# A change to a kernel

A Trainium2 kernel in Tile. Each change is traced through the code before it is run; then its result is given, and at the end why.

## The inputs

From the reference program:

~~~python
kernel_name = 'mk_gps_d4_gnn_r8_0fbc34'
~~~

The reference program's inputs, by name, type and shape:

~~~text
x: float32 [1250, 512]
src: int32 [20000]
dst: int32 [20000]
L0_gnn_W: float32 [512, 512]
L0_gnn_b: float32 [512]
L0_mix_ln1_g: float32 [2, 512]
L0_mix_ln1_b: float32 [2, 512]
L0_mix_ln2_g: float32 [2, 512]
L0_mix_ln2_b: float32 [2, 512]
L0_mix_Wq: float32 [2, 512, 512]
L0_mix_bq: float32 [2, 512]
L0_mix_Wk: float32 [2, 512, 512]
L0_mix_bk: float32 [2, 512]
L0_mix_Wv: float32 [2, 512, 512]
L0_mix_bv: float32 [2, 512]
L0_mix_Wo: float32 [2, 512, 512]
L0_mix_bo: float32 [2, 512]
L0_mix_proj: float32 [2, 256, 64]
L0_mix_W1: float32 [2, 512, 2048]
L0_mix_b1: float32 [2, 2048]
L0_mix_W2: float32 [2, 2048, 512]
L0_mix_b2: float32 [2, 512]
L0_ffn_gate_w: float32 [8, 512]
L0_ffn_w1: float32 [8, 512, 128]
L0_ffn_b1: float32 [8, 128]
L0_ffn_w2: float32 [8, 128, 512]
L0_ffn_b2: float32 [8, 512]
L0_ffn_sw1: float32 [512, 512]
L0_ffn_sb1: float32 [512]
L0_ffn_sw2: float32 [512, 512]
L0_ffn_sb2: float32 [512]
L1_gnn_W_l: float32 [512, 512]
L1_gnn_b_l: float32 [512]
L1_gnn_W_r: float32 [512, 512]
L1_gnn_gamma: float32 [512]
L1_gnn_beta: float32 [512]
L1_mix_norm_w: float32 [1, 1, 512]
L1_mix_w_qkv: float32 [512, 1536]
L1_mix_mem_kv: float32 [2, 8, 64, 8]
L1_mix_w_out: float32 [512, 512]
L1_mix_b_out: float32 [512]
L1_mix_out_norm_w: float32 [1, 1, 512]
L1_ffn_gw1: float32 [512, 256]
L1_ffn_gb1: float32 [256]
L1_ffn_gw2: float32 [256, 8]
L1_ffn_gb2: float32 [8]
L1_ffn_we1: float32 [8, 512, 1024]
L1_ffn_be1: float32 [8, 1024]
L1_ffn_we2: float32 [8, 1024, 512]
L1_ffn_be2: float32 [8, 512]
L2_gnn_W1: float32 [512, 512]
L2_gnn_b1: float32 [512]
L2_gnn_W2: float32 [512, 512]
L2_gnn_b2: float32 [512]
L2_mix_Wqkv: float32 [1536, 512]
L2_mix_Wout: float32 [512, 512]
L2_mix_bout: float32 [512]
L2_ffn_gate_w: float32 [512, 8]
L2_ffn_w1: float32 [8, 512, 256]
L2_ffn_w2: float32 [8, 256, 256]
L2_ffn_w3: float32 [8, 256, 512]
L2_ffn_n1: float32 [8, 256]
L2_ffn_n2: float32 [8, 256]
L3_gnn_W: float32 [512, 512]
L3_gnn_b: float32 [512]
L3_mix_W_v: float32 [512, 512]
L3_mix_W_theta: float32 [512, 512]
L3_ffn_gate_w: float32 [8, 512]
L3_ffn_w1: float32 [8, 512, 256]
L3_ffn_b1: float32 [8, 256]
L3_ffn_w2: float32 [8, 256, 512]
L3_ffn_b2: float32 [8, 512]
~~~

## The kernel

This version passes the check below. Parts that the changes do not touch are left out, as marked.

~~~python
from contextlib import ExitStack
import concourse.bass as bass
import concourse.tile as tile
from concourse import mybir
from concourse._compat import with_exitstack
from concourse.masks import make_identity
F32 = mybir.dt.float32
F16 = mybir.dt.float16
BF16 = mybir.dt.bfloat16
I32 = mybir.dt.int32
AF = mybir.ActivationFunctionType
OP = mybir.AluOpType
AX = mybir.AxisListType
T = 1250
D = 512
P = 128
NT, TP = 10, 125
NC = D // P
CH = [(0, 500), (500, 500), (1000, 250)]
H, C = 8, 64
E = 8
NB = 256
NE = 20000
EC = NE // TP
NMEM = 8
SL = 128
# ... lines 27 to 32 stand in the diff
    ("L0_ffn_b1", 8), ("L0_ffn_sb1", 4),
    ("L1_gnn_b_l", 4), ("L1_gnn_gamma", 4), ("L1_gnn_beta", 4),
    ("L1_mix_norm_w", 4), ("L1_ffn_gb1", 2), ("L1_ffn_be1", 64),
    ("L2_gnn_b1", 4), ("L2_ffn_n1", 16), ("L2_ffn_n2", 16), ("L3_ffn_b1", 16),
# ... lines 37 to 43 left out
def gps_d4_kernel(ctx: ExitStack, tc: tile.TileContext, a: dict, out: bass.AP):
# ... lines 45 to 49 left out
    wpool = ctx.enter_context(tc.tile_pool(name="wpool", bufs=3))
    dram = ctx.enter_context(tc.tile_pool(name="dram", bufs=1, space=bass.MemoryType.DRAM))
# ... lines 52 to 75 left out
    nc.gpsimd.iota(rev, pattern=[[0, NT], [-1, E]], base=E, channel_multiplier=0,
# ... lines 77 to 80 left out
    nc.gpsimd.affine_select(tri, onesh, pattern=[[1, TP]], base=-1, channel_multiplier=-1,
                            compare_op=OP.is_ge, fill=0.0)
    upto = const.tile([TP, E, E], F32, name="upto")
    nc.gpsimd.affine_select(upto, ones[:TP, :E * E].rearrange("p (a b) -> p a b", b=E),
                            pattern=[[1, E], [-1, E]], base=0, channel_multiplier=0,
                            compare_op=OP.is_ge, fill=0.0)
    def whole(name, shape, dt, pattern, base=0, mult=0):
        t = const.tile(shape, dt, name=name)
        nc.gpsimd.iota(t, pattern=pattern, base=base, channel_multiplier=mult,
# ... lines 90 to 93 left out
    for k in range(2):
        nc.gpsimd.iota(tokid[:, 0, k, :], pattern=[[1, NT]], base=0, channel_multiplier=0,
                       allow_small_or_imprecise_dtypes=True)
        nc.gpsimd.iota(tokid[:, 1, k, :], pattern=[[0, NT]], base=0, channel_multiplier=1,
                       allow_small_or_imprecise_dtypes=True)
    ks = const.tile([TP, 15], F32, name="ks")
    loadi = const.tile([1, NLOAD], F32, name="loadi")
    for o, pattern, base in ((ks[:, 0:10], [[SL, 10]], 0), (ks[:, 10:15], [[2 * SL, 5]], SL),
                             (loadi[:, :NPAIR], [[2, NPAIR]], 0),
                             (loadi[:, NPAIR:], [[1, NLOAD - NPAIR]], 2 * NPAIR)):
        nc.gpsimd.iota(o, pattern=pattern, base=base, channel_multiplier=0,
# ... lines 105 to 115 left out
    def bank():
        return psum.tile([P, 512], F32, tag="ps", name="ps")
# ... lines 118 to 132 left out
    def fea(c):
        return slice(c * P, (c + 1) * P)
    def mm(o, pairs):
        n = len(pairs)
        for i, (l, r) in enumerate(pairs):
            nc.tensor.matmul(o, l, r, start=(i == 0), stop=(i == n - 1))
    def transposed(src):
        ps = bank()
        for c in range(NC):
            nc.tensor.transpose(ps[:, tok(c)], src[:, fea(c)], ident[:TP, :TP])
        return ps[:, :NC * TP].rearrange("p (c t) -> p c t", t=TP)
    def ln_stats(src):
# ... lines 145 to 150 left out
        nc.scalar.activation(rstd, mv[:, :, 1], AF.Sqrt, bias=eps5[:TP])
# ... lines 152 to 156 left out
    def ln_one(o, src, t):
# ... lines 158 to 161 left out
        nc.scalar.activation(mv[:, 2:3], mv[:, 1:2], AF.Sqrt, bias=eps5[:TP])
# ... lines 163 to 186 left out
    def ln_rows(pool, rows, then):
        xT = trn(pool, "xnT")
        for t in range(NT):
# ... lines 190 to 193 left out
            nc.scalar.activation(mv[:, 2:3], mv[:, 1:2], AF.Sqrt, bias=eps5[:TP])
# ... lines 195 to 205 left out
        nc.vector.tensor_tensor(dst, ps, dst, op=OP.add)
# ... lines 207 to 210 left out
    def top2(sc):
        r = []
        for i in range(2):
# ... lines 214 to 218 left out
            first = S.small.tile([TP, NT], F32, tag="first", name="first")
            nc.vector.tensor_reduce(first, eq, AX.X, OP.max)
            oh = S.small.tile([TP, NT, E], F32, tag=f"oh{i}", name=f"oh{i}")
            nc.vector.tensor_tensor(oh, rev, bc(first, E), op=OP.is_equal)
# ... lines 223 to 228 left out
    def softmax8(lg):
        m = S.small.tile([TP, NT], F32, tag="sm", name="sm")
        nc.vector.tensor_reduce(m, lg, AX.X, OP.max)
        s = S.small.tile([TP, NT, E], F32, tag="sc", name="sc")
        nc.vector.tensor_tensor(s, lg, bc(m, E), op=OP.subtract)
# ... lines 234 to 236 left out
        nc.vector.tensor_tensor(s, s, bc(m, E), op=OP.mult)
        return s
    def combine(m1, oh1, m2, oh2, soft):
        w1 = S.small.tile([TP, NT], F32, tag="w1", name="w1")
        w2 = S.small.tile([TP, NT], F32, tag="w2", name="w2")
        if soft:
            nc.vector.tensor_tensor(w2, m2, m1, op=OP.subtract)
            nc.scalar.activation(w2, w2, AF.Exp)
            nc.vector.tensor_scalar(w1, w2, 1.0, None, op0=OP.add)
            nc.vector.reciprocal(w1, w1)
            nc.vector.tensor_tensor(w2, w2, w1, op=OP.mult)
        else:
# ... lines 249 to 252 left out
            nc.vector.tensor_tensor(w1, m1, s, op=OP.mult)
            nc.vector.tensor_tensor(w2, m2, s, op=OP.mult)
        comb = S.small.tile([TP, NT, E], F32, tag="comb", name="comb")
        nc.vector.tensor_tensor(comb, oh1, bc(w1, E), op=OP.mult)
        c2 = S.small.tile([TP, NT, E], F32, tag="c2", name="c2")
        nc.vector.tensor_tensor(c2, oh2, bc(w2, E), op=OP.mult)
        nc.vector.tensor_tensor(comb, comb, c2, op=OP.add)
        return comb, w1, w2
    def place(tmp, n_, oh1, oh2, w1, w2):
        def sm(name, shape, dt=F32):
            return (S.small if name in ("r_idx", "r_w", "r_exi") else tmp).tile(shape, dt, tag=name, name=name, bufs=1)
        v = nc.vector
        m = sm("r_m", [TP, NT + 1, E], BF16)
        v.tensor_tensor(m[:, :NT, :], oh1, oh2, op=OP.add)
        v.memset(m[:, NT, :], 0.0)
        ps = bank()
# ... lines 269 to 273 left out
        rank = sm("r_rank", [TP, NT + 1, E])
        v.tensor_copy(rank, ps[:TP, :w].rearrange("p (t e) -> p t e", e=E))
        le = sm("r_le", [TP, E, 15])
        v.tensor_tensor(le, ks[:, None, :].to_broadcast([TP, E, 15]), bc(rank[:, NT, :], 15), op=OP.is_lt)
        n = sm("r_n", [TP, 2, E])
# ... lines 279 to 281 left out
        pm = sm("r_pm", [TP, 2, E, E])
        for k in range(2):
            v.tensor_tensor(pm[:, k, :, :], upto, n[:, k:k + 1, :].to_broadcast([TP, E, E]), op=OP.mult)
        end = sm("r_end", [TP, 2, E])
        v.tensor_reduce(end, pm, AX.X, OP.add)
        base = sm("r_base", [TP, 1])
        v.tensor_scalar(base, end[:, 1, E - 1:E], 2.0, 2.0 * NPAIR, op0=OP.mult, op1=OP.max)
        th = sm("r_th", [1, 2, E])
        v.tensor_scalar(th[:, 0, :], end[:1, 0, :], base[:1, :], None, op0=OP.add)
        v.tensor_scalar(th[:, 1, :], end[:1, 1, :], 2.0, None, op0=OP.mult)
        le2 = sm("r_le2", [1, NLOAD, 2 * E])
        v.tensor_tensor(le2, bc(loadi, 2 * E), th.rearrange("p k e -> p (k e)")[:, None, :]
                        .to_broadcast([1, NLOAD, 2 * E]), op=OP.is_ge)
        ex = sm("r_ex", [1, NLOAD])
        v.tensor_reduce(ex, le2, AX.X, OP.add)
# ... lines 297 to 304 stand in the diff
        v.tensor_scalar(q[:, 1, :], n[:, 1, :], 2.0 * SL, None, op0=OP.mult)
        v.tensor_tensor(q[:, 2, :], end[:, 0, :], n[:, 0, :], op=OP.subtract)
        v.scalar_tensor_tensor(q[:, 2, :], end[:, 1, :], -2.0, q[:, 2, :], op0=OP.mult, op1=OP.add)
        v.tensor_scalar(q[:, 2, :], q[:, 2, :], base, float(SL), op0=OP.add, op1=OP.mult)
        def q_(k):
            return q[:, k:k + 1, :].to_broadcast([TP, NT, E])
        single = sm("r_single", [TP, NT, E])
        v.tensor_tensor(single, rank[:, :NT, :], q_(1), op=OP.is_ge)
        v.tensor_tensor(single, single, q_(2), op=OP.mult)
        slot = sm("r_slot", [TP, NT, E])
        v.tensor_tensor(slot, rank[:, :NT, :], q_(0), op=OP.add)
        v.tensor_tensor(slot, slot, single, op=OP.add)
        own = sm("r_own", [TP, 2, NT, E])
        v.tensor_tensor(own[:, 0], oh1, slot, op=OP.mult)
        v.tensor_tensor(own[:, 1], oh2, slot, op=OP.mult)
        slf = sm("r_slf", [TP, 2, NT])
# ... lines 321 to 323 left out
        ln = sm("r_ln", [TP, 2 * NT], I32)
        v.tensor_scalar(ln, sl, SL - 1, None, op0=OP.bitwise_and)
        ti = sm("r_ti", [TP, 2 * NT], I32)
        v.tensor_scalar(ti, sl, 7, None, op0=OP.logical_shift_right)
        lnh = sm("r_lnh", [TP, 2, 2 * NT], BF16)
        v.tensor_copy(lnh[:, 0, :], ln)
        v.tensor_copy(lnh[:, 1, :], ti)
        ohl = sm("r_ohl", [TP, 2 * NT, SL], BF16)
        v.tensor_tensor(ohl, bc(lnh[:, 0, :], SL), lanes[:, None, :].to_broadcast([TP, 2 * NT, SL]), op=OP.is_equal)
        oht = sm("r_oht", [TP, 3, 2 * NT, NTI], BF16)
        v.tensor_tensor(oht[:, 0], bc(lnh[:, 1, :], NTI), lanes[:, None, :NTI].to_broadcast([TP, 2 * NT, NTI]),
                        op=OP.is_equal)
        for k in range(2):
            v.tensor_tensor(oht[:, 1 + k], oht[:, 0], bc(tokid[:, k].rearrange("p k t -> p (k t)"), NTI), op=OP.mult)
        ps = bank()
        mm(ps[:, :2 * NTI].rearrange("p (k i) -> p k i", k=2), [(ohl[:, j, :], oht[:, 1:, j, :]) for j in range(2 * NT)])
        got = sm("r_got", [SL, 2, NTI])
        v.tensor_copy(got, ps[:, :2 * NTI].rearrange("p (k i) -> p k i", k=2))
        idf = sm("r_idf", [SL, NTI])
        v.scalar_tensor_tensor(idf, got[:, 0, :], float(TP), got[:, 1, :], op0=OP.mult, op1=OP.add)
        idx = sm("r_idx", [SL, NTI], I32)
        v.tensor_copy(idx, idf)
        def weights():
            rest = sm("r_rest", [TP, 2, NT])
            v.tensor_copy(rest[:, 0, :], w1)
            v.tensor_copy(rest[:, 1, :], w2)
            piece = sm("r_piece", [TP, 3, 2, NT], BF16)
# ... lines 351 to 354 left out
            ohw = sm("r_ohw", [TP, 3, 2 * NT, NTI], BF16)
            for k in range(3):
                v.tensor_tensor(ohw[:, k], oht[:, 0], bc(piece[:, k].rearrange("p k t -> p (k t)"), NTI), op=OP.mult)
            ps = bank()
            mm(ps[:, :3 * NTI].rearrange("p (k i) -> p k i", k=3),
               [(ohl[:, j, :], ohw[:, :, j, :]) for j in range(2 * NT)])
            w = sm("r_w", [SL, NTI])
# ... lines 362 to 375 stand in the diff
            w = self.weights(e, len(self.got))
            xg = []
            for t in tiles:
                g = self.pool.tile([SL, D], F32, tag="xg", name="xg", bufs=self.bufs)
                nc.gpsimd.indirect_dma_start(g, None, self.rows,
                                             bass.IndirectOffsetOnAxis(ap=self.idx[:, t:t + 1], axis=0))
                xg.append(g)
            self.got.append((tiles, w, xg))
# ... lines 384 to 393 stand in the diff
            ps = bank()
            for c in range(NC):
# ... lines 396 to 408 stand in the diff
                                         bass.IndirectOffsetOnAxis(ap=slots[n][:, k * NT + t:k * NT + t + 1], axis=0))
            nc.vector.tensor_tensor(x[:, t, :], x[:, t, :], y, op=OP.add)
    def gate_logits(xT, gw, kc=NC):
        ps = bank()
# ... lines 413 to 420 left out
        def tile(self, xT, t):
            mm(self.ps[:TP, t * E:(t + 1) * E], [(xT[:, c, tok(t)], self.gw[:, c, :]) for c in range(self.kc)])
# ... lines 423 to 445 left out
    def ffn_unit(pool, xT, w1, w2, act, b1, finish):
        for c0, cn in CH:
            hT = pool.tile([P, NC, 500], F32, tag="hT", name="hT", bufs=2)
            for f in range(NC):
                ps = bank()
                mm(ps[:, :cn], [(w1[:, c, fea(f)], xT[:, c, c0:c0 + cn]) for c in range(NC)])
                nc.scalar.activation(hT[:, f, :cn], ps[:, :cn], act, bias=b1(f))
            for t, o in tiles_of(c0, cn):
                finish(t, hT, slice(o, o + TP), w2)
    def plain_finish(dst):
        def f(t, hT, at, w2):
            ps = bank()
            mm(ps[:TP, :], [(hT[:, k, at], w2[:, k, :]) for k in range(NC)])
# ... lines 459 to 468 left out
    adj = dram.tile([T * T + P, 1], F32, name="adj")
    class Graph:
        def __init__(self, pool, first, x):
            self.pool = pool
            self.next = 0
            nc.vector.tensor_scalar(first, x[:, 7:, :].rearrange("p t d -> p (t d)")[:, :T], 3e38, 0.0,
                                    op0=OP.is_gt, op1=OP.is_lt)
# ... lines 476 to 481 stand in the diff
            pool = self.pool
            with tc.tile_pool(name="edges", bufs=1) as ep:
                half = EC // 2
                ei = ep.tile([half, 2, 2, TP], I32, name="ei")
                for k, n in enumerate(("src", "dst")):
                    nc.sync.dma_start(ei[:, k, :, :], a[n].rearrange("(p c e) -> p c e", c=2, e=TP))
                kf = ep.tile([half, 2, TP], F32, name="kf")
                nc.vector.tensor_scalar(kf, ei[:, 0], float(T), None, op0=OP.mult)
                nc.vector.tensor_tensor(kf, kf, ei[:, 1], op=OP.add)
                self.keys = dram.tile([EC, TP], F32, name="keys")
                nc.sync.dma_start(self.keys.rearrange("(p c) e -> p (c e)", c=2), kf.rearrange("p c e -> p (c e)"))
                self.key = pool.tile([TP, EC], F32, name="key")
                ps = bank()
                for c in range(2):
                    nc.tensor.transpose(ps[:TP, c * half:(c + 1) * half], kf[:, c, :], ident[:half, :half])
                nc.vector.tensor_copy(self.key.rearrange("p (h c) -> p c h", c=2),
                                      ps[:TP, :EC].rearrange("p (c h) -> p c h", c=2))
            self.waste = pool.tile([TP, 1], F32, name="waste")
            nc.gpsimd.iota(self.waste, pattern=[[0, 1]], base=T * T, channel_multiplier=1,
                           allow_small_or_imprecise_dtypes=True)
            self.off = pool.tile([TP, EC], F32, name="off")
            nc.vector.tensor_scalar(self.off, self.key, self.waste, None, op0=OP.subtract)
            self.mask = pool.tile([TP, TP], F32, name="mask")
            nc.gpsimd.affine_select(self.mask, ones[:TP, :TP], pattern=[[1, TP]], base=0,
                                    channel_multiplier=-1, compare_op=OP.is_ge, fill=128.0)
            no = self.pool.tile([TP, TP], F32, name="no")
            nc.vector.tensor_scalar(no, z[:, :TP], 3e38, 0.0, op0=OP.is_gt, op1=OP.is_lt)
            nc.vector.tensor_tensor(self.mask, self.mask, no, op=OP.add)
        def add(self):
# ... lines 511 to 525 left out
            m = pool.tile([TP, EG], F32, tag="first", name="first", bufs=2)
# ... lines 527 to 555 left out
    def inv_sqrt_deg(deg):
        r = S.small.tile([TP, NT], F32, tag="dis", name="dis")
        nc.scalar.activation(r, deg, AF.Sqrt, bias=ones[:TP, 0:1])
# ... lines 559 to 561 left out
        ps = bank()
        mm(ps[:TP, :], [(AT[:, s, tok(d)], src[:, s, :]) for s in range(NT)])
        return ps[:TP, :]
    def gained(xT, t, ps, gb):
        g, b, k = gb
        for c in range(NC):
            if c % 2:
                nc.scalar.activation(xT[:, c, tok(t)], ps[:, c, :], AF.Identity, bias=col(b, k + c), scale=col(g, k + c))
# ... lines 570 to 572 left out
    def l0_front(pool, x0, xn, hs):
# ... lines 574 to 577 left out
        before = None
        for t in range(NT + 1):
            if t < NT:
                mv = ln_one(xn[:, t, :], x0, t)
                r = S.small.tile([TP, 2], F32, tag="r2", name="r2", bufs=4)
                nc.vector.tensor_tensor(r[:, 0:1], mv[:, 2:3], mv[:, 2:3], op=OP.mult)
                nc.scalar.activation(r[:, 1:2], mv[:, 1:2], AF.Sqrt, bias=eps5[:TP], scale=r[:, 0:1])
# ... lines 585 to 598 left out
    def l0_gnn(hs, xn):
# ... lines 600 to 602 left out
        for t in range(NT):
# ... lines 604 to 606 left out
            nc.scalar.activation(u, u, AF.Relu, scale=dis[:, t:t + 1])
# ... lines 608 to 611 left out
    def l0_attention(pool, i, xm, yT=None, aside=lambda: None):
# ... lines 613 to 619 left out
        def proj_T(w, c, c0, cn, o, b):
            ps = bank()
            mm(ps[:, :cn], [(w[:, k, fea(c)], yT[:, k, c0:c0 + cn]) for k in range(NC)])
            nc.vector.tensor_scalar(o, ps[:, :cn], col(b, 4 * i + c), NORM, op0=OP.add, op1=OP.mult)
        with tc.tile_pool(name=f"kv{i}", bufs=1) as kp:
# ... lines 625 to 655 left out
            def dashes(kT, low, t0):
                ex = kp.tile([TP, 2, 2, NB], F32, tag="ex", name="ex", bufs=7)
                ps = [bank() for _ in range(2)]
# ... lines 659 to 662 left out
                for j in range(2):
                    nc.vector.tensor_reduce(low[:, j, t0:t0 + 2], ps[j][:TP, :].rearrange("p (u m) -> p u m", u=2),
                                            AX.X, OP.max, negate=True)
                    for u in range(2):
                        nc.scalar.activation(ex[:, j, u, :], ps[j][:TP, u * NB:(u + 1) * NB], AF.Exp,
                                             bias=low[:, j, t0 + u:t0 + u + 1])
                return ex
            def weighted(c, low, half):
# ... lines 671 to 684 left out
                for j in range(2):
                    nc.scalar.activation(f[:, j, :], f[:, j, :], AF.Exp, bias=ng[:, j:j + 1], scale=-1.0)
# ... lines 687 to 690 left out
            class Context:
                def __init__(self, c, vw, ex):
                    self.c, self.vw, self.ex = c, vw, ex
                    self.ps = [bank() for _ in range(2)]
                def step(self, k):
                    for u in range(2):
                        t = 2 * k + u
                        for j in range(2):
                            nc.tensor.matmul(self.ps[j][:C + 1, :NB], self.vw[j][:, t, :], self.ex[k][:, j, u, :],
                                             start=(t == 0), stop=(t == NT - 1))
                def end(self):
# ... lines 702 to 715 left out
            for c in range(NC):
                low = S.small.tile([TP, 2, NT], F32, tag="low", name="low")
                ex = []
                for k in range(NT // 2):
                    ex.append(dashes(kT, low, 2 * k))
# ... lines 721 to 734 left out
        with tc.tile_pool(name=f"q{i}", bufs=1) as qp:
# ... lines 736 to 799 left out
    def l0_mlp(pool, i, xm):
        yT = ln_T(pool, xm, ("L0_mix_ln2_g", "L0_mix_ln2_b", 4 * i))
        add_row(xm, row_bc(a["L0_mix_b2"][i]), nc.vector)
        with tc.tile_pool(name=f"mlp{i}", bufs=1) as mp:
            for u in range(4):
                w1 = load_w(a["L0_mix_W1"][i][:, u * D:(u + 1) * D])
                w2 = load_w(a["L0_mix_W2"][i][u * D:(u + 1) * D, :])
                ffn_unit(mp, yT, w1, w2, AF.Gelu, lambda f: col("L0_mix_b1", 16 * i + 4 * u + f),
                         plain_finish(xm))
    def layer0_mixers():
# ... lines 810 to 812 left out
        with tc.tile_pool(name="l0a", bufs=1) as pool:
            xn = nat(pool, "xn")
            hs = nat(pool, "hs")
            with tc.tile_pool(name="l0n", bufs=1) as lp:
# ... lines 817 to 838 left out
    def layer0_ffn():
        with tc.tile_pool(name="l0b", bufs=1) as pool:
# ... lines 841 to 850 left out
            comb, _, _ = combine(*top2(softmax8(lg)), soft=False)
            add_row(x, row_bc(a["L0_ffn_sb2"]))
            add_expert_bias(comb, a["L0_ffn_b2"])
            for g in range(2):
                w1 = wpool.tile([P, NC, D], F32, tag="w", name="w")
                for e in range(4):
                    nc.sync.dma_start(w1[:, :, fea(e)], a["L0_ffn_w1"][4 * g + e].rearrange("(c p) f -> p c f", p=P))
                w2 = load_w(a["L0_ffn_w2"][4 * g:4 * g + 4].rearrange("e f h -> (e f) h"))
                def finish(t, hT, at, w2):
                    for e in range(4):
                        ps = bank()
                        mm(ps[:TP, :], [(hT[:, e, at], w2[:, e, :])])
                        add_scaled(ps, comb, 4 * g + e, t)
                ffn_unit(pool, xT, w1, w2, AF.Relu, lambda f: col("L0_ffn_b1", 4 * g + f), finish)
            ffn_unit(pool, xT, load_w(a["L0_ffn_sw1"]), load_w(a["L0_ffn_sw2"]), AF.Relu,
                     lambda f: col("L0_ffn_sb1", f), plain_finish(x))
    class LinearAttention:
        def __init__(self, pool, xT, scale, rs=None, mem=None):
            self.xT, self.scale, self.rs, self.mem = xT, scale, rs, mem
            self.mix = pool.tile([P, NC, D], F32, tag="mix", name="mix")
        def q_start(self, pool, t, wq):
# ... lines 872 to 880 left out
            else:
                nc.scalar.activation(q, q, AF.Exp, scale=self.rs[:, t:t + 1])
# ... lines 883 to 892 left out
        def out(self, pool, wq, use):
            before = None
            for t in range(NT + 1):
                q = self.q_start(pool, t, wq) if t < NT else None
                if before is not None:
                    use(t - 1, self.q_end(pool, before))
# ... lines 899 to 906 left out
        def v_mem(self):
# ... lines 908 to 910 left out
            for c in range(NC):
                nc.tensor.transpose(ps[:NMEM, fea(c)], mvT[:, c, :], ident)
            self.mv = S.small.tile([NMEM, D], F32, tag="mvn", name="mvn", bufs=1)
            nc.scalar.copy(self.mv, ps[:NMEM, :])
        def k_start(self, kp, c, wk, row):
            nk = T if self.mem is None else T + NMEM
            kT = kp.tile([P, T + NMEM], F32, tag="kT", name="kT", bufs=2)
            for c0, cn in CH:
                ps = bank()
                mm(ps[:, :cn], [(wk[:, k, fea(c)], self.xT[:, k, c0:c0 + cn]) for k in range(NC)])
# ... lines 921 to 928 left out
            nc.scalar.activation(kT[:, :nk], kT[:, :nk], AF.Exp, bias=m[:, 0:1], accum_out=m[:, 1:2])
            nc.vector.reciprocal(m[:, 1:2], m[:, 1:2])
            if self.scale != 1.0:
                nc.vector.tensor_scalar(m[:, 1:2], m[:, 1:2], self.scale, None, op0=OP.mult)
            return kT, m
        def k_end(self, kp, c, kT, m, v, wo):
            kn = kp.tile([TP, NT, P], F32, tag="kn", name="kn", bufs=1)
            for t0 in range(0, NT, 4):
                k = min(4, NT - t0)
                ps = bank()
                for j in range(k):
                    nc.tensor.transpose(ps[:TP, fea(j)], kT[:, tok(t0 + j)], ident)
                copy(kn[:, t0:t0 + k, :], ps[:TP, :k * P].rearrange("p (t d) -> p t d", d=P))
            pairs = [(v[:, t, fea(c)], kn[:, t, :]) for t in range(NT)]
            if self.mem is not None:
# ... lines 944 to 947 left out
                pairs.append((self.mv[:, fea(c)], km))
# ... lines 949 to 958 left out
        def keys(self, kp, wk, row, v, wo):
            last = None
            for c in range(NC):
                k = self.k_start(kp, c, wk, row)
                if c:
                    self.k_end(kp, c - 1, *last, v, wo)
                last = k
            self.k_end(kp, NC - 1, *last, v, wo)
    SQD = 512.0 ** 0.5
    def layer1_mixers():
        scales = dram.tile([T, 1], F32, name="scales")
        with tc.tile_pool(name="l1x", bufs=1) as pool:
# ... lines 971 to 984 left out
            for t in range(NT):
                mv = ln_one(xn[:, t, :], x, t)
                n = S.small.tile([TP, 1], F32, tag="norm", name="norm", bufs=3)
                nc.scalar.activation(n, mv[:, 1:2], AF.Sqrt, scale=float(D))
# ... lines 989 to 996 left out
            with tc.tile_pool(name="l1k", bufs=1) as kp:
# ... lines 998 to 1003 left out
            for f in range(NC):
                for c0, cn in CH:
                    ps = bank()
                    mm(ps[:, :cn], [(xn[:, s, fea(f)], AT[:, s, c0:c0 + cn]) for s in range(NT)])
                    nc.vector.tensor_tensor(mT[:, f, c0:c0 + cn], ps[:, :cn], inv_in[:, c0:c0 + cn], op=OP.mult)
            hT = pool.tile([P, NC, T], F32, tag="n1", name="hT")
            for f in range(NC):
                st = S.small.tile([P, 5, 6], F32, tag="bst", name="bst")
                for c0, cn in CH:
                    ps = bank()
                    mm(ps[:, :cn], [(wr[:, c, fea(f)], xnT[:, c, c0:c0 + cn]) for c in range(NC)]
                       + [(wl[:, c, fea(f)], mT[:, c, c0:c0 + cn]) for c in range(NC)])
                    nc.scalar.activation(hT[:, f, c0:c0 + cn], ps[:, :cn], AF.Identity, bias=col("L1_gnn_b_l", f))
                    for k in range(c0 // 250, (c0 + cn) // 250):
                        nc.vector.bn_stats(st[:, k, :], hT[:, f, k * 250:(k + 1) * 250])
# ... lines 1019 to 1021 left out
                nc.scalar.activation(g[:, 0:1], mv[:, 1:2], AF.Sqrt, bias=eps5)
# ... lines 1023 to 1026 left out
                nc.scalar.activation(hT[:, f, :], hT[:, f, :], AF.Relu, bias=g[:, 1:2], scale=g[:, 0:1])
# ... lines 1028 to 1030 left out
            def turned_back(t):
                ps = bank()
                for c in range(NC):
                    nc.tensor.transpose(ps[:TP, fea(c)], hT[:, c, tok(t)], ident)
                add_to(x[:, t, :], ps[:TP, :])
            def use(t, rows):
                y = op.tile([TP, D], F32, tag="y", name="y", bufs=3)
                nc.vector.tensor_tensor(y, rows, b[:TP, :], op=OP.add)
                z = S.small.tile([TP, D], F32, tag="z", name="z")
                n = S.small.tile([TP, 1], F32, tag="norm", name="norm", bufs=3)
                nc.scalar.activation(z, y, AF.Square, accum_out=n)
                nc.scalar.activation(n, n, AF.Sqrt)
                nc.vector.tensor_scalar(n, n, 1e-12, None, op0=OP.max)
                nc.vector.reciprocal(n, n)
                nc.vector.scalar_tensor_tensor(y, y, n, ow[:TP, :], op0=OP.mult, op1=OP.mult)
                nc.gpsimd.tensor_tensor(x[:, t, :], x[:, t, :], y, op=OP.add)
                turned_back(t)
            with tc.tile_pool(name="l1o", bufs=1) as op:
                att.out(op, wq, use)
    def layer1_ffn():
        KH = 8
        rows = dram.tile([T, D], F32, name="rows1")
        with tc.tile_pool(name="l1o", bufs=1) as op:
            c0 = COL["L1_ffn_be1"]
            late = []
            def weights(e, n):
# ... lines 1057 to 1061 left out
                b1 = op.tile([P, KH], F32, tag="b1", name="b1", bufs=3)
                nc.sync.dma_start(b1, a["cols"][:, bass.ds(e * KH + c0, KH)])
# ... lines 1064 to 1066 left out
                return w[0:2], b1, w[2:4]
            with tc.tile_pool(name="l1b", bufs=1) as pool:
# ... lines 1069 to 1072 left out
                def then(xT, t):
                    for q0, cn in CH:
                        if q0 + cn != (t + 1) * TP:
                            continue
                        for f in range(2):
                            ps = bank()
                            mm(ps[:, :cn], [(w[:, c, fea(f)], xT[:, c, q0:q0 + cn]) for c in range(NC)])
                            nc.scalar.activation(gT[:, f, q0:q0 + cn], ps[:, :cn], AF.Relu, bias=col("L1_ffn_gb1", f))
                        for t, _ in tiles_of(q0, cn):
# ... lines 1082 to 1087 left out
                idx, exi, slot_weights = place(pool, 0, oh1, oh2, cw1, cw2)
                experts = Experts(op, rows, idx, exi, weights, ahead=1, bufs=5)
                experts.start()
                wsl = slot_weights()
# ... lines 1092 to 1109 stand in the diff
            xnT = trn(pool, "xnT")
            wv, wk = (load_w(a["L2_mix_Wqkv"][:, k * D:(k + 1) * D]) for k in (2, 1))
            wo = load_w(a["L2_mix_Wout"])
# ... lines 1113 to 1119 stand in the diff
            row = S.small.tile([P, D], F32, tag="bias", name="bias", bufs=1)
            r1, r2 = row_bc(a["L2_mix_bout"]), row_bc(a["L2_gnn_b2"])
            nc.gpsimd.tensor_tensor(row, r1, r2, op=OP.add)
            add_row(x, row)
            wq = load_w(a["L2_mix_Wqkv"][:, :D])
            w1, w2 = load_w(a["L2_gnn_W1"]), load_w(a["L2_gnn_W2"])
            with tc.tile_pool(name="l2k", bufs=1) as kp:
                att.keys(kp, wk, None, v, wo)
            with tc.tile_pool(name="l2o", bufs=1) as op:
                att.out(op, wq, lambda t, rows: add_to(x[:, t, :], rows))
            sT = pool.tile([P, NC, T], F32, tag="n2", name="sT")
            for f in range(NC):
                for c0, cn in CH:
                    ps = bank()
                    mm(ps[:, :cn], [(xn[:, s, fea(f)], AT[:, s, c0:c0 + cn]) for s in range(NT)])
                    nc.vector.tensor_tensor(sT[:, f, c0:c0 + cn], ps[:, :cn], xnT[:, f, c0:c0 + cn], op=OP.add)
            with tc.tile_pool(name="l2g", bufs=1) as gp:
                ffn_unit(gp, sT, w1, w2, AF.Relu, lambda f: col("L2_gnn_b1", f), plain_finish(x))
    def rsqrt(pool, v, tag):
# ... lines 1139 to 1141 left out
        nc.vector.tensor_scalar(h.bitcast(I32), v.bitcast(I32), 1, None, op0=OP.logical_shift_right)
        nc.vector.tensor_scalar(r.bitcast(I32), h.bitcast(I32), -1.0, float(0x5f3759df), op0=OP.mult, op1=OP.add)
        for _ in range(3):
            nc.vector.tensor_tensor(h, r, r, op=OP.mult)
            nc.vector.tensor_tensor(h, h, v, op=OP.mult)
            nc.vector.tensor_scalar(h, h, -0.5, 1.5, op0=OP.mult, op1=OP.add)
            nc.vector.tensor_tensor(r, r, h, op=OP.mult)
# ... lines 1149 to 1156 stand in the diff
                n = op.tile([P, 2], F32, tag=tag, name=tag, bufs=4)
                nc.sync.dma_start(n, a["cols"][:, bass.ds(e * 2 + COL[name], 2)])
                return n
            class Half:
# ... lines 1161 to 1168 left out
            def weights1(e, n):
                w1 = half1().rearrange("p (c n) -> p c n", c=NC)
                nc.sync.dma_start(w1, a["L2_ffn_w1"][bass.ds(e, 1), :, :].rearrange("o (c p) h -> p (o c) h", p=P))
                return w1
            with tc.tile_pool(name="l2b", bufs=1) as pool:
# ... lines 1174 to 1177 left out
                idx, exi, slot_weights = place(pool, 1, oh1, oh2, cw1, cw2)
                experts = Experts(op, rows, idx, exi, weights1)
                experts.start()
                wsl = slot_weights()
            with tc.tile_pool(name="l2e", bufs=1) as pool:
                def expert(i):
                    return nc.sync.value_load(exi[0:1, i:i + 1], min_val=0, max_val=E - 1)
                def square(h, ss):
                    z = pool.tile([SL, DH], F32, tag="z", name="z", bufs=2)
                    nc.scalar.activation(z, h, AF.Square, accum_out=ss)
                def turned(h, r, o, n):
                    ps = bank()
                    for j in range(n):
                        nc.vector.tensor_scalar(h[:, o + j, :], h[:, o + j, :], r[:, o + j:o + j + 1], None, op0=OP.mult)
                        for k in range(2):
                            nc.tensor.transpose(ps[:, (k * n + j) * SL:(k * n + j + 1) * SL], h[:, o + j, fea(k)], ident)
                    return ps[:, :2 * n * SL].rearrange("p (k s) -> p k s", k=2)
# ... lines 1195 to 1200 stand in the diff
                    def first(self, source):
                        self.h1 = pool.tile([SL, GT, DH], F32, tag="h1", name="h1", bufs=2)
                        ss = pool.tile([SL, GT], F32, tag="s1", name="s1", bufs=2)
                        self.at, o = [], 0
                        for _ in self.loads:
                            tiles, w1, xg = next(source)
                            n = len(tiles)
                            xgT = by_feature(pool, xg)
                            ps = bank()
                            for j in range(n):
                                mm(ps[:, j * DH:(j + 1) * DH], [(xgT[:, c, j * SL:(j + 1) * SL], w1[:, c, :]) for c in range(NC)])
                            nc.scalar.activation(self.h1[:, o:o + n, :], ps[:, :n * DH].rearrange("p (j d) -> p j d", d=DH),
                                                 AF.Gelu)
                            for j in range(o, o + n):
# ... lines 1215 to 1221 stand in the diff
                        ss = pool.tile([SL, GT], F32, tag="s2", name="s2", bufs=2)
                        for i, (o, tiles) in zip(self.loads, self.at):
                            n = len(tiles)
                            e = expert(i)
                            w2 = op.tile([P, 2, DH], F32, tag="w2", name="w2", bufs=4)
                            nc.sync.dma_start(w2, a["L2_ffn_w2"][bass.ds(e, 1), :, :].rearrange("o (c p) h -> p (o c) h", p=P))
                            n1 = cols_of(e, "L2_ffn_n1", "n1")
                            pt = turned(self.h1, self.r1, o, n)
                            for k in range(2):
                                nc.vector.tensor_scalar(self.h1T[:, k, o * SL:(o + n) * SL], pt[:, k, :], n1[:, k:k + 1], None,
                                                        op0=OP.mult)
                            ps = bank()
                            for j in range(n):
                                mm(ps[:, j * DH:(j + 1) * DH],
                                   [(self.h1T[:, k, (o + j) * SL:(o + j + 1) * SL], w2[:, k, :]) for k in range(2)])
                            nc.scalar.activation(self.h2[:, o:o + n, :], ps[:, :n * DH].rearrange("p (j d) -> p j d", d=DH),
# ... lines 1238 to 1244 stand in the diff
                            e = expert(i)
                            w3 = half3().rearrange("p (c n) -> p c n", c=2)
                            nc.sync.dma_start(w3, a["L2_ffn_w3"][bass.ds(e, 1), :, :].rearrange("o (c p) h -> p (o c) h", p=P))
                            n2 = cols_of(e, "L2_ffn_n2", "n2")
                            pt = turned(self.h2, self.r2, o, n)
                            sT = pool.tile([P, 2, 2 * SL], F32, tag="sT", name="sT", bufs=3)
                            for k in range(2):
                                nc.vector.scalar_tensor_tensor(sT[:, k, :n * SL], pt[:, k, :], n2[:, k:k + 1],
                                                               self.h1T[:, k, o * SL:(o + n) * SL], op0=OP.mult, op1=OP.add)
# ... lines 1254 to 1271 stand in the diff
            dis = inv_sqrt_deg(degI)
            w = load_w(a["L3_gnn_W"])
            wv = load_w(a["L3_mix_W_v"])
            wt = load_w(a["L3_mix_W_theta"])
# ... lines 1276 to 1282 stand in the diff
                    nc.tensor.matmul(sums[c][:, c * P:], xn[:, t, fea(c)], xn[:, t, c * P:],
                                     start=(t == 0), stop=(t == NT - 1))
                ps = bank()
# ... lines 1286 to 1290 left out
            for c in range(1, NC):
                ps = bank()
                for k in range(c):
                    nc.tensor.transpose(ps[:, fea(k)], gram[:, k, fea(c)], ident)
# ... lines 1295 to 1305 left out
            for c in range(NC):
                ps = bank()
                mm(ps, [(gram[:, k, fea(c)], wv[:, k, :]) for k in range(NC)])
# ... lines 1309 to 1319 left out
            for c in range(NC):
                ps = bank()
                mm(ps, [(wt[:, k, fea(c)], half[:, k, :]) for k in range(NC)])
# ... lines 1323 to 1329 left out
    def layer3_ffn():
        DF = 256
        rows = dram.tile([T, D], F32, name="rows3")
        with tc.tile_pool(name="l3o", bufs=1) as op:
            def weights(e, n):
                w = wpool.tile([P, NC, D], F32, tag="w", name="w").rearrange("p c n -> p (c n)")
                w1 = w[:, :NC * DF].rearrange("p (c n) -> p c n", c=NC)
                w2 = w[:, NC * DF:].rearrange("p (c n) -> p c n", c=2)
                b1 = op.tile([P, 2], F32, tag="b1", name="b1", bufs=3)
                nc.sync.dma_start(w1, a["L3_ffn_w1"][bass.ds(e, 1), :, :].rearrange("o (c p) f -> p (o c) f", p=P))
                nc.sync.dma_start(b1, a["cols"][:, bass.ds(e * 2 + COL["L3_ffn_b1"], 2)])
                nc.sync.dma_start(w2, a["L3_ffn_w2"][bass.ds(e, 1), :, :].rearrange("o (k p) d -> p (o k) d", p=P))
                return w1, b1, w2
            with tc.tile_pool(name="l3b", bufs=1) as pool:
# ... lines 1344 to 1347 left out
                idx, exi, slot_weights = place(pool, 2, oh1, oh2, cw1, cw2)
                experts = Experts(op, rows, idx, exi, weights)
                experts.start()
# ... lines 1351 to 1371 stand in the diff
        with tc.tile_pool(name="small", bufs=2) as S.small:
            stage()
_TURNED = ["L0_gnn_W", "L0_ffn_gate_w", "L1_gnn_W_l", "L1_gnn_W_r", "L2_mix_Wqkv", "L2_mix_Wout",
           "L3_mix_W_v", "L3_mix_W_theta", "L3_ffn_gate_w"]
def _layout(inputs):
    import numpy as np
    given = {k: np.asarray(v) for k, v in inputs.items()}
    packed = {n for n, _ in COLS}
    arrays = {k: np.ascontiguousarray(v.T if k in _TURNED else v) for k, v in given.items() if k not in packed}
    arrays["L0_mix_proj"] = np.ascontiguousarray(given["L0_mix_proj"].transpose(0, 2, 1))
    arrays["cols"] = np.ascontiguousarray(
        np.concatenate([given[n].reshape(-1, P) for n, _ in COLS], axis=0).T)
# ... lines 1384 to 1400 left out
~~~

## The check

Each version is built for the chip and then run in the instruction-level simulator with its race detector on. The run must end, and the outputs must be finite and agree with the reference within bounds. A version can fail by a data race, a semaphore race, a deadlock, NaN or inf, wrong values, a read of memory that it has not written, or a refusal by the build. The simulator fills memory that was never written with NaN and refuses most reads of bytes that still belong to an earlier tile. Tile gives a tile its slot at its first write; tiles of one tag take their slots in the order in which the code first writes them, while other ready work may be reordered; a deadlock over slots is found when the kernel is built. The race detector takes semaphore waits and drains, with what follows from them, as order. Queue order serves between TensorE's matmuls and transposes, except in the row-tile case below; on another engine it does not order a compute instruction's write after an earlier compute instruction's read, whatever the distance. It also counts as data races, when nothing orders them, two engines on one PSUM bank and 32-partition quadrant, reads included; two matmuls from different row tiles of one tiling mode into one bank and quadrant; and two Pool instructions in which different Q7 cores both read or both write the same 16 partitions, the cores being counted from each operand's start partition. A wait on an engine's compute instruction covers its earlier compute instructions. Most reads of SBUF or PSUM bytes last written under another tensor's name are refused, padding included.

## Change 1, to the kernel above

~~~diff
--- before.py
+++ after.py
@@ -27,6 +27,7 @@
 NTI = 27
 NPAIR = 9
 NLOAD = 18
+RARE = 3
 COLS = [
     ("L0_mix_ln1_g", 8), ("L0_mix_ln1_b", 8), ("L0_mix_ln2_g", 8), ("L0_mix_ln2_b", 8),
     ("L0_mix_bq", 8), ("L0_mix_bk", 8), ("L0_mix_b1", 32),
@@ -297,8 +298,9 @@
         ge = sm("r_ge", [1, NLOAD])
         v.tensor_scalar(ge, loadi, base[:1, :], -float(E), op0=OP.is_ge, op1=OP.mult)
         v.tensor_tensor(ex, ex, ge, op=OP.add)
-        exi = sm("r_exi", [1, NLOAD], I32)
-        v.tensor_scalar(exi, ex, float(E - 1), None, op0=OP.min)
+        exi = sm("r_exi", [1, NLOAD + 1], I32)
+        v.tensor_scalar(exi[:, :NLOAD], ex, float(E - 1), None, op0=OP.min)
+        v.tensor_scalar(exi[:, NLOAD:], end[:1, 0, E - 1:E], base[:1, :], None, op0=OP.add)
         q = sm("r_q", [TP, 3, E])
         v.tensor_tensor(q[:, 0, :], end[:, 1, :], n[:, 1, :], op=OP.subtract)
         v.tensor_scalar(q[:, 0, :], q[:, 0, :], 2.0 * SL, None, op0=OP.mult)
@@ -362,14 +364,17 @@
             v.tensor_reduce(w, ps[:, :3 * NTI].rearrange("p (k i) -> p i k", k=3), AX.X, OP.add)
             return w
         return idx, exi, weights
-    LOADS = [l for k in range(NPAIR) for l in ((k, (2 * k, 2 * k + 1)), (NPAIR + k, (2 * NPAIR + k,)))]
+    LOADS = ([l for k in range(NPAIR) for l in ((k, (2 * k, 2 * k + 1)), (NPAIR + k, (2 * NPAIR + k,)))
+              if l[0] < NLOAD - RARE] + [(k, (NPAIR + k,)) for k in range(NLOAD - RARE, NLOAD)])
+    OFTEN = NLOAD - RARE
     class Experts:
         def __init__(self, pool, rows, idx, exi, weights, ahead=2, bufs=6):
             self.pool, self.rows, self.idx, self.exi = pool, rows, idx, exi
             self.weights, self.ahead, self.bufs = weights, ahead, bufs
             self.got = []
+            self.most = OFTEN
         def fetch(self):
-            if len(self.got) == NLOAD:
+            if len(self.got) == self.most:
                 return
             i, tiles = LOADS[len(self.got)]
             e = nc.sync.value_load(self.exi[0:1, i:i + 1], min_val=0, max_val=E - 1)
@@ -384,10 +389,17 @@
         def start(self):
             for _ in range(self.ahead):
                 self.fetch()
-        def __iter__(self):
-            for n in range(NLOAD):
+        def each(self, first, last):
+            for n in range(first, last):
                 self.fetch()
                 yield self.got[n]
+        def run(self, use):
+            use(range(OFTEN), self.each(0, OFTEN))
+            used = nc.values_load(self.exi[0:1, NLOAD:NLOAD + 1], min_val=2 * NPAIR, max_val=NTI)
+            with tc.If(used > NTI - RARE):
+                self.most = NLOAD
+                self.start()
+                use(range(OFTEN, NLOAD), self.each(OFTEN, NLOAD))
     def by_feature(pool, xg):
         xgT = pool.tile([P, NC, 2 * SL], F32, tag="xgT", name="xgT", bufs=2)
         for j, g in enumerate(xg):
@@ -396,13 +408,13 @@
                 nc.tensor.transpose(ps[:, fea(c)], g[:, fea(c)], ident)
             nc.vector.tensor_copy(xgT[:, :, j * SL:(j + 1) * SL], ps.rearrange("p (c s) -> p c s", c=NC))
         return xgT
-    def put(pool, ps, i, yd, scale):
+    def put(pool, ps, i, scale):
         y = pool.tile([SL, D], F32, tag="y", name="y", bufs=3)
         nc.scalar.mul(y, ps, scale)
         nc.scalar.dma_start(yd[i * SL:(i + 1) * SL, :], y)
-    yds = [dram.tile([NTI * SL, D], F32, name=f"yd{n}") for n in range(3)]
+    yd = dram.tile([NTI * SL, D], F32, name="yd")
     slots = [const.tile([TP, 2 * NT], I32, name=f"slots{n}") for n in range(3)]
-    def arrive(pool, n, yd, t):
+    def arrive(pool, n, t):
         for k in range(2):
             y = pool.tile([TP, D], F32, tag=f"came{k}", name=f"came{k}", bufs=2)
             nc.gpsimd.indirect_dma_start(y, None, yd,
@@ -476,6 +488,10 @@
             for t in range(NT):
                 move(nc.gpsimd, adj[t * TP * T:(t + 1) * TP * T, :].rearrange("(p d) o -> p (d o)", d=T), first)
             nc.gpsimd.dma_start(adj[T * T:T * T + TP, :], first[:, 0:1])
+            n = RARE * SL // 4
+            for k in range(4):
+                r = (NTI - RARE) * SL + k * n
+                nc.gpsimd.dma_start(yd[r:r + n, :], first[:n, :D])
             self.count = pool.tile([TP, EC], F32, name="count")
             self.cell = pool.tile([TP, EC], I32, name="cell")
         def start(self, z):
@@ -1092,18 +1108,20 @@
                 add_expert_bias(comb, a["L1_ffn_be2"], pool)
             with tc.tile_pool(name="l1e", bufs=1) as pool:
                 late.append(pool)
-                for tiles, (w1, b1, w2), xg in experts:
-                    xgT = by_feature(pool, xg)
-                    ns = len(tiles) * SL
-                    hT = [pool.tile([P, NC, 2 * SL], F32, tag=f"hT{u}", name=f"hT{u}", bufs=2) for u in range(2)]
-                    for f in range(KH):
-                        ps = bank()
-                        mm(ps[:, :ns], [(w1[f // NC][:, c, fea(f % NC)], xgT[:, c, :ns]) for c in range(NC)])
-                        nc.scalar.activation(hT[f // NC][:, f % NC, :ns], ps[:, :ns], AF.Gelu, bias=b1[:, f:f + 1])
-                    for j, t in enumerate(tiles):
-                        ps = bank()
-                        mm(ps, [(hT[k // NC][:, k % NC, j * SL:(j + 1) * SL], w2[k // NC][:, k % NC, :]) for k in range(KH)])
-                        put(pool, ps, t, yds[0], wsl[:, t:t + 1])
+                def use(_, loads):
+                    for tiles, (w1, b1, w2), xg in loads:
+                        xgT = by_feature(pool, xg)
+                        ns = len(tiles) * SL
+                        hT = [pool.tile([P, NC, 2 * SL], F32, tag=f"hT{u}", name=f"hT{u}", bufs=2) for u in range(2)]
+                        for f in range(KH):
+                            ps = bank()
+                            mm(ps[:, :ns], [(w1[f // NC][:, c, fea(f % NC)], xgT[:, c, :ns]) for c in range(NC)])
+                            nc.scalar.activation(hT[f // NC][:, f % NC, :ns], ps[:, :ns], AF.Gelu, bias=b1[:, f:f + 1])
+                        for j, t in enumerate(tiles):
+                            ps = bank()
+                            mm(ps, [(hT[k // NC][:, k % NC, j * SL:(j + 1) * SL], w2[k // NC][:, k % NC, :]) for k in range(KH)])
+                            put(pool, ps, t, wsl[:, t:t + 1])
+                experts.run(use)
     def layer2_mixers():
         with tc.tile_pool(name="l2x", bufs=1) as pool:
             xn = nat(pool, "n1")
@@ -1113,7 +1131,7 @@
             att = LinearAttention(pool, xnT, 1.0)
             v = nat(pool, "n2")
             for t in range(NT):
-                arrive(pool, 0, yds[0], t)
+                arrive(pool, 0, t)
                 ln_one(xn[:, t, :], x, t)
                 nc.scalar.copy(xnT[:, :, tok(t)], transposed(xn[:, t, :]))
                 att.v_tile(v, t, wv)
@@ -1149,8 +1167,7 @@
         return r
     def layer2_ffn():
         DH = 256
-        GL = 6
-        GT = 3 * GL // 2
+        GT = 9
         rows = dram.tile([T, D], F32, name="rows2")
         with tc.tile_pool(name="l2o", bufs=1) as op:
             def cols_of(e, name, tag):
@@ -1195,6 +1212,7 @@
                 class Group:
                     def __init__(self, loads):
                         self.loads = loads
+                        self.n = sum(len(LOADS[k][1]) for k in range(NLOAD) if LOADS[k][0] in loads)
                     def means(self, ss, tag):
                         nc.vector.tensor_scalar(ss, ss, 1.0 / DH, 1e-6, op0=OP.mult, op1=OP.add)
                         return rsqrt(pool, ss, tag)
@@ -1215,7 +1233,7 @@
                                 square(self.h1[:, j, :], ss[:, j:j + 1])
                             self.at.append((o, tiles))
                             o += n
-                        self.r1 = self.means(ss, "r1")
+                        self.r1 = self.means(ss[:, :self.n], "r1")
                     def second(self):
                         self.h1T = pool.tile([P, 2, GT * SL], F32, tag="h1T", name="h1T", bufs=2)
                         self.h2 = pool.tile([SL, GT, DH], F32, tag="h2", name="h2", bufs=2)
@@ -1238,7 +1256,7 @@
                                                  AF.Gelu)
                             for j in range(o, o + n):
                                 square(self.h2[:, j, :], ss[:, j:j + 1])
-                        self.r2 = self.means(ss, "r2")
+                        self.r2 = self.means(ss[:, :self.n], "r2")
                     def third(self):
                         for i, (o, tiles) in zip(self.loads, self.at):
                             n = len(tiles)
@@ -1254,18 +1272,20 @@
                             for j, t in enumerate(tiles):
                                 ps = bank()
                                 mm(ps, [(sT[:, k, j * SL:(j + 1) * SL], w3[:, k, :]) for k in range(2)])
-                                put(pool, ps, t, yds[1], wsl[:, t:t + 1])
-                source = iter(experts)
-                g = [Group([LOADS[n][0] for n in range(k, k + GL)]) for k in range(0, NLOAD, GL)]
-                g[0].first(source)
-                g[1].first(source)
-                g[0].second()
-                g[2].first(source)
-                g[1].second()
-                g[0].third()
-                g[2].second()
-                g[1].third()
-                g[2].third()
+                                put(pool, ps, t, wsl[:, t:t + 1])
+                def use(loads, source):
+                    n = len(loads) // 3
+                    g = [Group([LOADS[k][0] for k in loads[i * n:(i + 1) * n]]) for i in range(3)]
+                    g[0].first(source)
+                    g[1].first(source)
+                    g[0].second()
+                    g[2].first(source)
+                    g[1].second()
+                    g[0].third()
+                    g[2].second()
+                    g[1].third()
+                    g[2].third()
+                experts.run(use)
     def layer3_mixers():
         with tc.tile_pool(name="l3a", bufs=1) as pool:
             xn, xnT, hs = nat(pool, "xn"), trn(pool, "xnT"), nat(pool, "hs")
@@ -1276,7 +1296,7 @@
             b = row_bc(a["L3_gnn_b"])
             sums = [bank() for _ in range(NC)]
             for t in range(NT):
-                arrive(pool, 1, yds[1], t)
+                arrive(pool, 1, t)
                 ln_one(xn[:, t, :], x, t)
                 nc.scalar.copy(xnT[:, :, tok(t)], transposed(xn[:, t, :]))
                 for c in range(NC):
@@ -1351,21 +1371,23 @@
                 wsl = slot_weights()
                 add_expert_bias(comb, a["L3_ffn_b2"], pool)
             with tc.tile_pool(name="l3e", bufs=1) as pool:
-                for tiles, (w1, b1, w2), xg in experts:
-                    xgT = by_feature(pool, xg)
-                    ns = len(tiles) * SL
-                    hT = pool.tile([P, 2, 2 * SL], F32, tag="hT", name="hT", bufs=3)
-                    for f in range(2):
-                        ps = bank()
-                        mm(ps[:, :ns], [(w1[:, c, fea(f)], xgT[:, c, :ns]) for c in range(NC)])
-                        nc.scalar.activation(hT[:, f, :ns], ps[:, :ns], AF.Gelu_apprx_tanh, bias=b1[:, f:f + 1])
-                    for j, t in enumerate(tiles):
-                        ps = bank()
-                        mm(ps, [(hT[:, k, j * SL:(j + 1) * SL], w2[:, k, :]) for k in range(2)])
-                        put(pool, ps, t, yds[2], wsl[:, t:t + 1])
+                def use(_, loads):
+                    for tiles, (w1, b1, w2), xg in loads:
+                        xgT = by_feature(pool, xg)
+                        ns = len(tiles) * SL
+                        hT = pool.tile([P, 2, 2 * SL], F32, tag="hT", name="hT", bufs=3)
+                        for f in range(2):
+                            ps = bank()
+                            mm(ps[:, :ns], [(w1[:, c, fea(f)], xgT[:, c, :ns]) for c in range(NC)])
+                            nc.scalar.activation(hT[:, f, :ns], ps[:, :ns], AF.Gelu_apprx_tanh, bias=b1[:, f:f + 1])
+                        for j, t in enumerate(tiles):
+                            ps = bank()
+                            mm(ps, [(hT[:, k, j * SL:(j + 1) * SL], w2[:, k, :]) for k in range(2)])
+                            put(pool, ps, t, wsl[:, t:t + 1])
+                experts.run(use)
             with tc.tile_pool(name="take", bufs=1) as pool:
                 for t in range(NT):
-                    arrive(pool, 2, yds[2], t)
+                    arrive(pool, 2, t)
                     move(nc.sync, out[tok(t), :], x[:, t, :])
     for stage in (layer0_mixers, layer0_ffn, layer1_mixers, layer1_ffn,
                   layer2_mixers, layer2_ffn, layer3_mixers, layer3_ffn):
~~~

### Trace

1. Hunks in order.
 - `RARE = 3` is a new constant.
 - `exi` grows from [1, 18] to [1, 19] I32; column 18 is written from `end` and `base`.
 - `LOADS` is reordered, and `OFTEN` = 15 is added.
 - `Experts` gains `most`, `each` and `run`, with a runtime `tc.If`.
 - `put` and `arrive` use one DRAM tile `yd` in place of `yds[0..2]`.
 - `Graph.__init__` writes rows of `yd` from `first`.
 - The layer 1 loop becomes `use`.
 - Layer 2 has `GT = 9`, `Group.n`, sliced `ss`, and groups built inside `use`.
 - The layer 3 loop becomes `use`.

2. `LOADS`. For k = 0 the filter keeps (0,(0,1)) and (9,(18,)). For k = 5 it keeps (5,(10,11)) and (14,(23,)). For k = 6 to 8 it keeps only the pairs. That is 9 + 6 = 15 entries. The appended ones are (15,(24,)), (16,(25,)), (17,(26,)). The old rule gave load 15 = 9+6 the tile 18+6 = 24, the same. All 27 tiles appear once, and the three rare loads are at list indices 15 to 17.

3. Does `exi[:, 18]` hold the number of tiles in use? `end[:, 0, E-1]` is the running sum of singles over all experts, and `base` is max(2·pairs, 18). Singles start at tile `base`: `q[:, 2, :]` adds `base`, and `th[:, 0, :]` is `end` plus `base`. The first tile beyond the last single is therefore `base + end[0, 0, 7]`. If it is at most 24, no token slot lies in tiles 24 to 26. With `used` = 25 the branch is taken, since 25 > 24, which is the edge needed.

4. Is `max_val=NTI` safe? Two experts per token give 2500 assignments. Ceilings to 128 over eight experts give at most floor((2500 + 8·127)/128) = 27 tiles. With fewer than nine pairs, base is 18 and there is at most one single per expert: at most 26. The minimum is 18. An even split of about 312 per expert gives 3 tiles, 1 pair and 1 single each: 18 + 8 = 26, so the branch can really be taken. Both paths have to be right.

5. The new VectorE write: `exi[:, NLOAD:]` is [1,1] I32, input `end[:1, 0, 7:8]` F32, scalar `base[:1, :]` F32, all at partition 0 in SBUF. The values are small integers and convert exactly. `values_load` reads column 18, written by that instruction under the same name. `r_exi` is in `S.small`, which outlives `run` within the stage. Closes.

6. Trips of `fetch`. Layers 2 and 3, `ahead` 2: `start` fetches 0 and 1, trip 0 fetches 2, trip 7 fetches 9, trip 12 fetches 14, and trips 13 and 14 return at `len(self.got) == self.most`, 15. In the branch `most` = 18; `start` fetches 15 and 16, trip 15 fetches 17, trips 16 and 17 fetch nothing. Layer 1, `ahead` 1: `start` fetches 15, trip 15 fetches 16, trip 16 fetches 17, trip 17 none. `self.got[n]` always exists. No rare load is fetched outside the branch, so no prefetch is left without its consumer.

7. Layer 2 groups, n = 5. Group 0 holds pair, single, pair, single, pair: 8 tiles. Group 1 holds single, pair, single, pair, single: 7. Group 2 holds pair 5, single 14, pairs 6, 7 and 8: 2+1+2+2+2 = 9. `GT` = 9 covers the largest. In the branch n = 1 and each group has 1 tile.

8. Are unwritten columns of `ss` read? Group 1 writes columns 0 to 6, and `means(ss[:, :self.n])` takes 0 to 6; `self.n` sums the same `LOADS` entries, as load numbers are unique. `turned` reads `r[:, o + j]` with o + j < `self.n`. `h1`, `h2` and `h1T` are read only at columns o to o+n that were written. Closes. The allocation inside `rsqrt` is left out; it stands outside `layer2_ffn`, so `GT` is not in its scope.

9. Can slots jam across the branch? `h1` and `h1T`, two buffers each: in the branch g0.first and g1.first take two `h1`, g0.second frees one before g2.first takes it, and g0.third frees an `h1T` before g2.second. This is the order of the old schedule. The earlier groups' tiles have all their readers before the branch.

10. The half tiles of `wpool`: the body of `Half` is left out, but each call takes 1024 of 2048 words, so two calls plausibly share one tile. With 15 calls the eighth tile of `half1` and of `half3` would then have a half used before the branch and a half used inside. Say A and B are these, both held to the end of the branch at worst. Load 16 takes the third slot as C, shared by 16 and 17. `half3` needs a new tile D at g1.third, which comes after g1.first and g2.first, the last readers of C. C was first written inside, so it can be freed inside, and D takes its slot. Before the branch A holds one slot while the `half3` tiles alternate over the other two. Three buffers suffice even on the bad assumption.

11. Layer 1 and layer 3 in the branch: each load's `xgT`, `hT`, `y` and `xg` are allocated and consumed inside; `xg` needs at most 3 of 5 or 6 buffers. Layer 1's weights are partly left out; its prefetch is no deeper than before.

12. Initialization of `yd`: `n` = 3·128/4 = 96. r = 3072, 3168, 3264, 3360, ending at 3456 = 27·128. The source `first[:96, :D]` has 1250 columns, so 512 fit. `first` holds 0: `is_gt` 3e38 gives 0 for finite x or else 1, and `is_lt` 0.0 gives 0. Tiles 0 to 23 are put unconditionally in layer 1. So every row of `yd` is written under that name before the first `arrive`, provided `Graph` is built in layer 0; its call is left out, yet its adjacency serves the GNN of the early layers.

13. Stale rows: if layer 2 skips the branch, rows 3072 and up keep layer 1 values or zeros. By step 3 no slot index points there. Finite and unread.

14. Sharing one `yd`: the layer 2 `put` writes rows that `arrive(pool, 0, t)` gathered in `layer2_mixers`. The gather names the whole `yd` and `put` names a slice of it, so Tile's access history gives the write-after-read wait, and the read-after-write one for `arrive`. The Trainium skill states that DMAs on different queues are not ordered except by completion semaphores; Tile emits those for tracked tiles. The order also covers the zero fill on the Pool queue against the later puts on the scalar queue.

15. The branch itself: `values_load` gives the value to the engines, and `tc.If` makes its contents one scheduled unit, semaphores included. Is PSUM accumulation cut by it? Every `mm` inside starts and stops inside, and each `bank()` is fresh. The Trainium skill says a function absent from the active ScalarE set does not fault but gives wrong values; it also says the back end places table loads per block, so a skipped block does not carry a load that the following block relies on.

16. Weighing: no wrong index, unwritten byte or cycle was found. The riskiest new access is the gather from the shared `yd` after a branch that may be skipped; it closes by the zero fill `nc.gpsimd.dma_start(yd[r:r + n, :], first[:n, :D])` and by slots staying below `used`. Remaining doubt lies in `Half` and `rsqrt`, whose bodies are left out, and in tiles that straddle the branch. The forecast is a pass.

Verdict before the run: it passes the check (chance of passing: 75 in 100).

### Result

The version passed the check. It also gave the right result on a Trainium2 chip.

## Why change 1 passed

A near version read memory that it had not written, or went out of bounds:

~~~text
RuntimeError: Attempt to read data for sbuf tensor s1_12846 (id: 1379) accessed memory that's potentially conflicting with
  - xnT_12435 (line 131, id: 1300)
~~~

From that version to this one:

~~~diff
--- before.py
+++ after.py
@@ -1213,4 +1213,5 @@
                     def __init__(self, loads):
                         self.loads = loads
+                        self.n = sum(len(LOADS[k][1]) for k in range(NLOAD) if LOADS[k][0] in loads)
                     def means(self, ss, tag):
                         nc.vector.tensor_scalar(ss, ss, 1.0 / DH, 1e-6, op0=OP.mult, op1=OP.add)
@@ -1233,5 +1234,5 @@
                             self.at.append((o, tiles))
                             o += n
-                        self.r1 = self.means(ss, "r1")
+                        self.r1 = self.means(ss[:, :self.n], "r1")
                     def second(self):
                         self.h1T = pool.tile([P, 2, GT * SL], F32, tag="h1T", name="h1T", bufs=2)
@@ -1256,5 +1257,5 @@
                             for j in range(o, o + n):
                                 square(self.h2[:, j, :], ss[:, j:j + 1])
-                        self.r2 = self.means(ss, "r2")
+                        self.r2 = self.means(ss[:, :self.n], "r2")
                     def third(self):
                         for i, (o, tiles) in zip(self.loads, self.at):
~~~

The change most easily breaks at the group sums of layer 2. Before it, each group took six loads alternating pair and single: 3·2 + 3·1 = 9 tiles, exactly `GT`, so `self.means(ss, "r1")` read only written columns. Now `use` splits 15 loads into three groups of five, with 8, 7 and 9 tiles, and inside the branch into groups of one load and one tile. `ss` is still `[SL, GT]`, while `square(self.h1[:, j, :], ss[:, j:j + 1])` fills only that group's columns.

`self.n = sum(len(LOADS[k][1]) ...)` and `ss[:, :self.n]` keep `means` to the written columns: 0 to 7, 0 to 6, 0 to 8, or column 0 alone. Later reads through `r[:, o + j:o + j + 1]` stay in the same range.

The near version differs only in lacking these lines. It read all nine columns; its message names a read of `s1` that meets bytes of `xnT`, an earlier tile. The reader is likely the `tensor_scalar` in `means`, and likely first for group 0, whose column 8 is unwritten; the message does not name the instruction. The rule is the check's: most reads of bytes that still belong to an earlier tile are refused.

The trace in hindsight. The forecast was right. Step 8, resting on the counts of step 7 (8, 7 and 9 tiles), decided it: it names the slice that the near version lacks.



Step 10 rested on a guess at the body of `Half`, and step 8 on the left-out allocation in `rsqrt`. Step 12 rested on the left-out call of `Graph`. Step 15's remark on skipped blocks goes beyond the page, which says only that the back end places table loads per block.

The pass settles that the build found no slot deadlock across the branch and that no unwritten `yd` row was refused. The chip run gave the right result as well. Whether the run took the branch is not shown.

To carry over. When loop groups change from equal to unequal sizes but keep a tile sized for the largest, check that every whole-tile read is cut to the columns the group wrote.
